# A change to a kernel

A Trainium2 kernel in raw Bass. Each change is traced through the code before it is run; then its result is given, and at the end why.

## The inputs

From the reference program:

~~~python
kernel_name = 'mk_gnn_preln_d4_gnn_r64_25ff53'
~~~

The reference program's inputs, by name, type and shape:

~~~text
x: float32 [100000, 64]
src: int32 [50000]
dst: int32 [50000]
edge_attr_32: float32 [50000, 32]
edge_weight: float32 [50000]
L1_gnn_W: float32 [64, 64]
L1_gnn_b: float32 [64]
L2_gnn_W1: float32 [64, 64]
L2_gnn_b1: float32 [64]
L2_gnn_W2: float32 [64, 64]
L2_gnn_b2: float32 [64]
L3_gnn_mW1: float32 [160, 128]
L3_gnn_mb1: float32 [128]
L3_gnn_mW2: float32 [128, 64]
L3_gnn_mb2: float32 [64]
L3_gnn_uW1: float32 [128, 128]
L3_gnn_ub1: float32 [128]
L3_gnn_uW2: float32 [128, 64]
L3_gnn_ub2: float32 [64]
~~~

## The kernel

This version passes the check below. Parts that the changes do not touch are left out, as marked.

~~~python
from contextlib import ExitStack
import concourse.bass as bass
from concourse import mybir
P = 128
N = 100000
E = 50000
D = 64
DE = 32
DH = 128
EC = -(-E // P)
T = EC + 1
ELAST = E - (P - 1) * EC
# ... lines 13 to 18 left out
W = G * D
HB = G // 2
# ... lines 21 to 28 left out
assert G == 14 and T % (2 * G) == 0 and NU % 4 == 0 and W % P == 0
# ... lines 30 to 36 left out
class Signal:
# ... lines 38 to 41 left out
    def at(self, i, key):
        if key in self.early:
            if isinstance(i, int) and i == 0:
                return self.sem, self.early.index(key) + 1
            i = i - 1
        at = self.keys.index(key) + 1
        if self.early and isinstance(i, int) and i == self.n - 1:
            at = self.late.index(key) + 1
        return self.sem, i * len(self.keys) + (len(self.early) + at)
# ... lines 51 to 54 left out
    def raise_by(self, instruction, key):
        self.check(key)
        instruction.then_inc(self.sem, 1)
# ... lines 58 to 63 left out
    def at(self, j, key):
        return self.sem, (j + (key in self.late)) * len(self.keys) + self.keys.index(key) + 1
# ... lines 66 to 68 left out
    def raise_by(self, instruction, key):
        self.check(key)
        instruction.then_inc(self.sem, 1)
# ... lines 72 to 77 left out
class Settled:
    def __init__(self, engine, passed):
        self.engine, self.passed = engine, passed
    def wait_ge(self, sem, value):
        self.engine.wait_ge(sem, value)
        if not isinstance(value, int):
            self.engine.sem_inc(self.passed, 1)
class Own:
    def __init__(self, engine, sem):
        self.engine, self.sem, self.before, self.per, self.k, self.i = engine, sem, 0, 0, 0, 0
    def start(self):
        self.before, self.k = self.k, 0
# ... lines 90 to 101 left out
def steps(engine, n, body, last_apart=False):
# ... lines 103 to 107 left out
def gnn(nc, x, src, dst, edge_attr, edge_weight, W1g, b1g, W2a, b2a, W2b, b2b, mW1, mb1, mW2, mb2, uW1, ub1,
        uW2, ub2, out):
    ctx = ExitStack()
    with ctx:
        def sb(name, shape, dt=F32):
            return ctx.enter_context(nc.sbuf_tensor(name, shape, dt))
        def sem(name):
            return ctx.enter_context(nc.semaphore(name))
# ... lines 116 to 215 left out
        ccu = [[t[:, :, :].rearrange("p g d -> p (g d)")[:, j * W:j * W + W].rearrange("p (g d) -> p g d", d=D)
                for j in range(3)] for t in cc]
        lane_x, lane_y, lane_h, lane_o = ([wide[q][:, j] for q in range(2)] for j in range(4))
        lane_v, lane_z = [ccu[q][2] for q in range(2)], zz
# ... lines 220 to 241 left out
        tp = [ctx.enter_context(nc.psum_tensor(f"tp{b}", [P, 1024], F32)) for b in range(2)]
        mm = [ctx.enter_context(nc.psum_tensor(f"mm{b}", [P, 1024], F32)) for b in range(2)]
        key_p = [*tp, mm[0]]
        lane_p = mm
        def flat(t, n=W):
            return (t if isinstance(t, bass.AP) else t[:, :, :]).rearrange("p g d -> p (g d)")[:, 0:n]
        def full(t):
            return t if isinstance(t, bass.AP) else t[:, :, :]
# ... lines 250 to 300 left out
        class Phase:
            def __init__(self, name, lns, rows_,
                         turned=None, copied=None, product=None, hidden=None, second=None,
                         taken=None, message=None, slot=None, krow=None, picked=None,
# ... lines 305 to 314 left out
                self.turned = signal("turned", turned)
                self.copied = signal("copied", copied)
# ... lines 317 to 319 left out
                self.taken = signal("taken", taken)
# ... lines 321 to 334 left out
        class Dense:
# ... lines 336 to 344 left out
            rows = Ticks(sem("dense_rows_ready"), [("h2", 0), ("h3", 1), ("h3", 0), ("h1", 1), ("h1", 0), ("h2", 1)],
                         [("h2", 0), ("h3", 1), ("h3", 0)])
            taken = Ticks(sem("dense_taken"), [("x3", 1), ("x3", 0), ("out", 1), ("x2", 1), ("out", 0), ("x2", 0)],
                          [("x3", 1), ("x3", 0), ("out", 1), ("out", 0)])
            turned = Ticks(sem("dense_turned"), [("h2", 0), ("h3", 1), ("h3", 0), ("h1", 1), ("h1", 0), ("h2", 1)],
                           [("h2", 0), ("h3", 1), ("h3", 0)])
            copied = Ticks(sem("dense_copied"), [("h2", 0), ("h3", 1), ("h3", 0), ("h1", 1), ("h1", 0), ("h2", 1)],
                           [("h2", 0), ("h3", 1), ("h3", 0)])
            product = Ticks(sem("dense_product"), [("h2", 0), ("even", 1), ("odd", 1), ("even", 0), ("h1", 1), ("odd", 0),
                                                   ("h1", 0), ("h2", 1)],
                            [("h2", 0), ("even", 1), ("odd", 1), ("even", 0), ("odd", 0)])
            hidden = Ticks(sem("dense_hidden"), [("h2", 0), ("even", 1), ("odd", 1), ("even", 0), ("odd", 0), ("h2", 1)],
                           [("h2", 0), ("even", 1), ("odd", 1), ("even", 0), ("odd", 0)])
            second = Ticks(sem("dense_second"), [("h2", 0), ("h3", 1), ("h3", 0), ("h2", 1)],
                           [("h2", 0), ("h3", 1), ("h3", 0)])
        dn = Dense
        dn_load = [sem(f"dense_loaded{q}") for q in LANES]
        per_column = [("g", b, g) for b in B2K for g in range(G)]
        per_half = [("k", b, j) for b in B2K for j in B2K]
        hops = []
        for k in range(2):
            sums = per_unit("m") if k == 0 else [("m", b, q) for b in B2K for q in range(HB)]
            f = Phase(f"hop{k}", [("l", B2K)] if k == 0 else [], per_unit("m"),
                      picked=per_half if k == 0 else None, compared=per_half,
                      merged=sums, sums=sums, slot=per_unit("i") if k == 1 else None,
                      in_free=per_unit("x") if k == 1 else None)
            f.reached = Signal(sem(f"hop{k}_reached"), per_half) if k == 0 else None
            f.key_row = Signal(sem(f"hop{k}_key_row"), per_column) if k == 0 else None
            f.counted = Signal(sem(f"hop{k}_counted"), per_column) if k == 0 else None
            f.got = [sem(f"hop{k}_gathered{b}") for b in B2K] if k == 0 else None
            f.load = [sem(f"hop{k}_loaded{b}") for b in B2K] if k == 1 else None
            f.keys = [sem(f"hop{k}_keys_loaded{b}") for b in B2K] if k == 1 else None
            f.added = sem(f"hop{k}_added") if k == 0 else [sem(f"hop{k}_added_{n}") for n in ("even", "odd")]
            hops.append(f)
        sp_ = []
        for k in range(2):
            v = per_unit("v") if k == 1 else None
            v_back = v[::-1] if k == 1 else None
            f = Phase(f"s{k}", [("l", B2K)], v_back, turned=v_back, copied=v_back, product=v, taken=v,
                      ga_free=per_unit("g")[::-1] if k == 1 else None,
                      state_ready=per_unit("x"), acc_ready=per_unit("a"))
            f.got = [sem(f"s{k}_gathered{b}") for b in B2K]
            f.load = [sem(f"s{k}_loaded{b}") for b in B2K] if k == 1 else None
            f.stored = [sem(f"s{k}_sums_stored{b}") for b in B2K]
            f.kept = [sem(f"s{k}_state_stored{b}") for b in B2K]
            sp_.append(f)
        T_EARLY = ("ef", "us", "vd", "ud", "d1", "d2", "s3", "d3", "h3", "x", "g")
        T_TURNED = per_unit("m0", "m1", "vd", "ef", "us", "ud", "u0", "u1")
        T_MLP = per_unit("m0", "m1", "us", "ud", "u0", "u1")
        tt = Phase("t", [("d1", B2K), ("d2", B2K), ("s3", B2K), ("d3", B2K)],
                   per_unit("vd", "agg", "us", "ud", "h3"),
                   turned=T_TURNED, copied=T_TURNED,
                   product=per_unit("m0", "m1", "vd", "us", "ud", "u0", "u1"),
                   hidden=T_MLP, second=T_MLP, message=per_unit("m0", "m1"),
                   taken=per_unit("vd", "us", "ud", "u0", "u1"), acc_ready=per_unit("a"),
                   in_free=per_unit("x"), gx_free=per_unit("g"), ga_free=per_unit("g"), o_ready=per_unit("o"),
                   early=T_EARLY, n=STEPS)
        tt.load = [sem(f"t_loaded{b}") for b in range(2)]
        tt.got_a = [sem(f"t_sums_gathered{b}") for b in range(2)]
        tt.load_x = [sem(f"t_nodes_loaded{b}") for b in range(2)]
        tt.kept = [sem(f"t_suffix_stored{b}") for b in range(2)]
        tt.written = [sem(f"t_rows_written{b}") for b in range(2)]
        s_border = sem("border_dve_steps")
# ... lines 408 to 414 stand in the diff
            one_pass(0, 0, True, 1, 0)
            with engine.Fori(1, STEPS) as i:
                one_pass(0, i, False, i + 1, i)
            for n in range(BETWEEN):
                one_pass(None, None, False, STEPS + 1 + n, STEPS + n, between if n == 0 else None)
            one_pass(1, 0, True, S1_AT, S1_AT - 1)
            with engine.Fori(1, S1_LOOP - last_apart) as i:
                one_pass(1, i, False, i + S1_AT, i + (S1_AT - 1))
            for i in range(S1_LOOP - last_apart, STEPS):
                j, l = S1_AT + i, S1_AT + i - 1
                idle_pass[0] = j
                one_pass(1, i, False, j if j < DSTEPS else None, l if l < DSTEPS else None)
        block = ctx.enter_context(nc.Block())
        def drow(i, b):
            if isinstance(i, int):
                return min((2 * i + b) * P * G, N - P * G)
            return (2 * i + b) * (P * G)
        def ecol(i, b):
            return (2 * i + b) * G
        def tcol(i, b):
            return (U - 1 - b) * G - 2 * G * i
        def pair_sums(b, g):
            bank = (HB * b + g // 2) % 4
            at = bank % 2 * 512 + g % 2 * D
            return tp[bank // 2][:, at:at + D]
        def added1(i, b):
            return [(s, 32 * (HB * i + (0 if b else n))) for s, n in zip(hops[1].added, (-3, -4))]
        def tunit(i, b):
            return U - 1 - b - 2 * i
        @block.sync
        def _(sp):
            after = Settled(sp, s_passed)
            n = (P - 1) * EC
            def load_edges(dst, src, edge_weight, loaded):
                for t, s in ((dst_i, dst), (src_i, src), (wt, edge_weight)):
                    sp.dma_start(t[0:P - 1, 0:EC], s[0:n].rearrange("(p c) -> p c", c=EC)).then_inc(loaded, 16)
                    sp.dma_start(t[P - 1:P, 0:ELAST], s[n:E].rearrange("(p c) -> p c", p=1)).then_inc(loaded, 16)
                sp.dma_start(nxt_i[0:P - 1, 0:EC], dst[1:n + 1].rearrange("(p c) -> p c", c=EC)).then_inc(loaded, 16)
                sp.dma_start(nxt_i[P - 1:P, 0:ELAST - 1], dst[n + 1:E].rearrange("(p c) -> p c", p=1)).then_inc(loaded, 16)
                sp.dma_start(prv_i[0:1, 1:EC], dst[0:EC - 1].rearrange("(p c) -> p c", p=1)).then_inc(loaded, 16)
                sp.dma_start(prv_i[1:P - 1, 0:EC], dst[EC - 1:n - 1].rearrange("(p c) -> p c", c=EC)).then_inc(loaded, 16)
                sp.dma_start(prv_i[P - 1:P, 0:ELAST], dst[n - 1:E - 1].rearrange("(p c) -> p c", p=1)).then_inc(loaded, 16)
                with nc.allow_non_contiguous_dma(reason="126 single keys"):
                    sp.dma_start(kn_i[0:P - 2, :], dst[EC:n].rearrange("(p c) -> p c", c=EC)[:, EC - 1:EC]).then_inc(loaded, 16)
            after.wait_ge(s_pad, 8)
            load_edges(dst, src, edge_weight, s_edges)
            after.wait_ge(s_const, 1)
            lo, hi = slice(0, D), slice(D, P)
            for o, s in ((wg[lo, 0:D], W1g), (wg[hi, D:P], W1g), (w2a[lo, 0:D], W2a), (w2a[hi, D:P], W2a),
                         (w2b[lo, 0:D], W2b), (w2b[hi, D:P], W2b), (m1[:, :], mW1[0:P, :]), (m2[:, :], mW2),
                         (u1[:, :], uW1), (u1s[lo, 0, :], uW1[0:D, :]), (u1s[hi, 1, :], uW1[0:D, :]),
                         (u2[:, :], uW2)):
                sp.dma_start(o, s).then_inc(s_weights, 16)
            for j in range(4):
                sp.dma_start(m1e[DE * j:DE * j + DE, j, :], mW1[P:P + DE, :]).then_inc(s_weights, 16)
            for j, v in enumerate((b1g, b2b, mb2, ub2)):
                for p in range(3):
                    sp.dma_start(bias_f[p:p + 1, j, :].rearrange("p (r d) -> p r d", d=D),
                                 v.rearrange("(p r d) -> p r d", p=1, r=1).broadcast_to([1, 512 // D, D])).then_inc(s_weights, 16)
            with nc.allow_non_contiguous_dma(reason="bias columns"):
                for o, v in ((bcol[lo, 0:1], b2a), (bcol[hi, 0:1], b2a), (bcol[:, 1:2], mb1), (bcol[:, 2:3], ub1)):
# ... lines 476 to 498 left out
            for u in range(U):
                i, b = u // 2, u % 2
                sp.wait_ge(hops[0].got[b], 16 * G * (i + 1))
                sp.dma_start(rows(xu)[:, ecol(i, b) * D:ecol(i, b) * D + W], flat(ga[b])).then_inc(s_kept[b], 16)
# ... lines 503 to 511 left out
            def hop_load(i, b):
                sp.dma_start(flat(hin[b]), rows(hop)[:, bass.ds(tcol(i, b) * D, W)]).then_inc(hops[1].load[b], 16)
# ... lines 514 to 529 left out
            def dense_next(j, q):
                if j is not None and not (isinstance(j, int) and j == DSTEPS - 1):
                    after.wait_ge(*dn.taken.at(j, ("x2", q)))
                    dense_load(j + 1, q)
            def dense_store(l, q):
                if l is not None:
                    after.wait_ge(*dn.taken.at(l, ("out", q)))
                    if isinstance(l, int) and l == DSTEPS - 1 and q == 0:
                        after.wait_ge(s_dense[1], 16 * DSTEPS)
                    sp.dma_start(node_rows(out, l, q), full(lane_o[q])).then_inc(s_dense[q], 16)
            def source_load(i, b):
                for t, s in ((xin, xs1), (hin, ms1)):
                    sp.dma_start(flat(t[b]), s[:, bass.ds(ecol(i, b) * D, W)]).then_inc(sp_[1].load[b], 16)
            def source_state(k, i, b):
                f, at = sp_[k], bass.ds(ecol(i, b) * D, W)
                after.wait_ge(*f.state_ready.at(i, ("x", b)))
                state, rest = ((ga, xs1), (h, ms1)) if k == 0 else ((xw, xs2), (h, hs2))
                for t, s in (state, rest):
                    sp.dma_start(s[:, at], flat(t[b])).then_inc(f.kept[b], 16)
            def source_sums(k, i, b):
                f, at = sp_[k], bass.ds(ecol(i, b) * D, W)
                after.wait_ge(*f.acc_ready.at(i, ("a", b)))
                sp.dma_start(rows(tables[k])[:, at], flat(acc[b])).then_inc(f.stored[b], 16)
            def one_pass(k, i, first, j, l, between=None):
# ... lines 554 to 557 left out
                if k == 1 and not (isinstance(i, int) and i == STEPS - 1):
                    for b in B2K:
                        after.wait_ge(*sp_[1].taken.at(i, ("v", b)))
# ... lines 561 to 573 left out
            for s in hops[1].added:
                after.wait_ge(s, 32 * HB * STEPS)
# ... lines 576 to 578 left out
            def t_load(i, b):
                at = bass.ds(tcol(i, b) * D, W)
                for t, s in ((xin, xs2), (hin, hs2), (a3, rows(tables[0])), (a4, rows(tables[1]))):
                    sp.dma_start(flat(t[b]), s[:, at]).then_inc(tt.load[b], 16)
                if not (isinstance(i, int) and i == 0):
                    after.wait_ge(*tt.gx_free.at(i - 1, ("g", b)))
                sp.dma_start(flat(gx[b]), rows(xu)[:, at]).then_inc(tt.load_x[b], 16)
                n = (P - 1) * EC
                c = tcol(i, b)
                first = isinstance(i, int) and i == 0 and b == 0
# ... lines 589 to 593 left out
            def tail(i, b, c):
                n = (P - 1) * EC
                left = ELAST - c if isinstance(c, int) else G
# ... lines 597 to 604 left out
            def t_body(i, more_steps=True):
                for b in B2K:
                    after.wait_ge(*tt.rows.at(i, ("agg", b)))
                    sp.dma_start(rows(suffix)[:, bass.ds(tcol(i, b) * D, W)].rearrange("p (g d) -> p g d", d=D),
# ... lines 609 to 636 left out
        def _(pool):
# ... lines 638 to 712 left out
            def hop0(i, more_steps=True):
                for b in B2K:
# ... lines 715 to 721 left out
                    for q in range(HB):
                        if not (isinstance(i, int) and i == 0 and b == 0 and q == 0):
                            after.wait_ge(f.added, 32 * ((2 * i + b) * HB + q))
# ... lines 725 to 747 left out
            def hop1(i, first):
                f = hops[1]
                for b in B2K:
                    after.wait_ge(*f.slot.at(i, ("i", b)))
                    for q in range(HB):
                        after.wait_ge(*f.sums.at(i, ("m", b, q)))
                        if not (first and b == 0 and q < 2):
                            after.wait_ge(f.added[(HB * b + q) % 2], 32 * (HB * i + (HB * b + q) // 2))
                        for g in (2 * q, 2 * q + 1):
                            nc.gpsimd.indirect_dma_start(
                                xu, bass.IndirectOffsetOnAxis(osl[b][:, g:g + 1], 0), acc[b][:, g, :], None,
                                bounds_check=all_max, oob_is_err=True,
                                compute_op=ALU.add).then_inc(f.added[(HB * b + q) % 2], 16)
            steps(pool, STEPS, hop1)
            for s in hops[1].added:
                after.wait_ge(s, 32 * HB * STEPS)
# ... lines 764 to 831 left out
        def _(pe):
            def turn(o, blocks, signal, key):
                for j, blk in enumerate(blocks):
                    w = blk.shape[1]
                    t = nc.tensor.transpose(o[0:w, j * P:j * P + P], blk, ident[:, :])
                signal.raise_by(t, key)
            def product(o, weights, src_, b, extra=None, signal=None, key=None):
                for c in range(0, W, 512):
                    n = min(512, W - c)
                    t = nc.tensor.matmul(o[:, c:c + n], weights, flat(src_)[:, c:c + n], start=True, stop=extra is None)
# ... lines 842 to 848 left out
            def by_row(o, sources, weights, k, signal, key):
                w = weights.shape[1]
                for n_src, src_ in enumerate(sources):
                    for c in range(0, HB * w, 512):
                        n = min(512, HB * w - c)
# ... lines 854 to 861 left out
            nc.tensor.matmul(mm[0][:, 0:1], ones[:, :], small[:, 11:12], start=True, stop=True).then_inc(s_answer, 1)
# ... lines 863 to 885 left out
            def picks(f, i, b, unit, first):
                at = bass.ds(unit * P, P)
                for j, columns in enumerate(HALF):
# ... lines 889 to 893 left out
                    for g in columns:
                        t = nc.tensor.matmul(mm[j][:, (g - columns[0]) * P:(g - columns[0] + 1) * P], pick[:, g, :],
# ... lines 896 to 910 left out
                    if g > 1:
                        pe.wait_ge(*f.counted.at(i, ("g", b, g - 2)))
                    elif b == 1:
                        pe.wait_ge(*f.counted.at(i, ("g", 0, g + G - 2)))
                    elif not first:
                        pe.wait_ge(*f.counted.at(i - 1, ("g", 1, g + G - 2)))
                    at = g % 2 * 512
                    f.key_row.raise_by(nc.tensor.matmul(tp[1][:, at:at + KEYS], reach[:, g * P:g * P + P], key_steps,
                                                        start=True, stop=True), ("g", b, g))
            def hop0(i, first=False, more_steps=True):
                f = hops[0]
                key_rows(f, i, 0, first)
                picks(f, i, 1, 2 * i + 1, first)
                if not first:
                    pe.wait_ge(*f.sums.at(i - 1, ("m", 1)))
                merges(f, i, 0, tp[0])
                key_rows(f, i, 1, first)
                if more_steps:
                    picks(f, i + 1, 0, 2 * i + 2, False)
                pe.wait_ge(*f.sums.at(i, ("m", 0)))
                merges(f, i, 1, tp[0])
            picks(hops[0], 0, 0, 0, True)
            hop0(0, first=True)
            with pe.Fori(1, STEPS - 1) as i:
                hop0(i)
            hop0(STEPS - 1, more_steps=False)
            def hop1(i, first):
                f = hops[1]
                for b in B2K:
                    pe.wait_ge(*f.rows.at(i, ("m", b)))
                    if first:
                        pe.wait_ge(*hops[0].sums.at(STEPS - 1, ("m", b)))
                    else:
                        pe.wait_ge(*f.sums.at(i - 1, ("m", b, HB - 1)))
                    for q in range(HB):
                        if q in (0, len(HALF[0]) // 2):
                            pe.wait_ge(*f.compared.at(i, ("k", b, int(q > 0))))
                        for g in (2 * q, 2 * q + 1):
                            o, mine = pair_sums(b, g), (g % 2) * P
                            alone = first and b == 0 and q == 0
                            for n in range(2):
                                t = nc.tensor.matmul(o, equal_run[:, 2 * q + n, mine:mine + P], us[b][:, 2 * q + n, :],
                                                     start=n == 0, stop=alone and n == 1)
                            if alone:
                                continue
                            if g % 2 == 0 and q:
                                pe.wait_ge(*f.sums.at(i, ("m", b, q - 1)))
                            elif g % 2 == 0 and b:
                                pe.wait_ge(*f.sums.at(i, ("m", 0, HB - 1)))
                            elif g % 2 == 0:
                                pe.wait_ge(*f.sums.at(i - 1, ("m", 1, HB - 1)))
                            passed = acc[b] if q else acc[1 - b]
                            for n in range(2):
                                c = (2 * q - 2 + n) % G
                                t = nc.tensor.matmul(o, equal_run[:, c, 2 * P + mine:3 * P + mine], passed[:, c, :],
                                                     start=False, stop=n == 1)
                        f.merged.raise_by(t, ("m", b, q))
            steps(pe, STEPS, hop1, last_apart=True)
            def dense_turn(j, n, q):
                if j is None:
# ... lines 971 to 984 stand in the diff
                    dn.product.skip(pe, (n, q), idle_pass[0])
                    return
                if n == "odd":
                    pe.wait_ge(*dn.hidden.at(j, ("even", q)))
                else:
                    pe.wait_ge(*dn.copied.at(j, ("h2" if n == "h2" else "h3", q)))
                weights = w2a[:, :] if n == "h2" else u1s[:, int(n == "odd"), :]
                product(mm[q], weights, lane_v[q], q, None, dn.product, (n, q))
            def dense_back(j, n, q):
                if j is None:
                    dn.second.skip(pe, (n, q), idle_pass[0])
                    return
                if n == "h2":
                    pe.wait_ge(*dn.hidden.at(j, ("h2", q)))
                    by_row(mm[q], [flat(lane_z[q])], w2b[:, :], B2, dn.second, (n, q))
                else:
                    pe.wait_ge(*dn.hidden.at(j, ("odd", q)))
                    by_row(mm[q], [flat(lane_z[q]), flat(lane_v[q])], u2[:, :], BU, dn.second, (n, q))
            def source_turn(i, b, first):
                f = sp_[1]
                pe.wait_ge(*f.rows.at(i, ("v", b)))
                if not first:
                    pe.wait_ge(*f.taken.at(i - 1, ("v", b)))
                turn(tp[b], [flat(us[b])[:, j * P:j * P + P] for j in range(HB)], f.turned, ("v", b))
            def source_product(i, b):
                f = sp_[1]
                pe.wait_ge(*f.copied.at(i, ("v", b)))
                by_row(tp[b], [flat(vt[b])], wg[:, :], BG, f.product, ("v", b))
            def sums_span(k):
                pe.wait_ge(*sp_[k].acc_ready.at(STEPS - 1, ("a", 1)))
# ... lines 1015 to 1020 stand in the diff
                    source_product(i, 0)
                    source_product(i, 1)
                dense_turn(l, "h2", 0)
                dense_wide(l, "h2", 0)
                dense_back(l, "h2", 0)
                if between is not None:
                    sums_span(between)
                dense_turn(l, "h3", 1)
                dense_wide(l, "even", 1)
                dense_wide(l, "odd", 1)
                dense_back(l, "h3", 1)
                dense_turn(l, "h3", 0)
                dense_turn(j, "h1", 1)
                dense_wide(l, "even", 0)
                dense_first(j, 1)
                dense_wide(l, "odd", 0)
                dense_back(l, "h3", 0)
                dense_turn(j, "h1", 0)
                dense_turn(j, "h2", 1)
                dense_first(j, 0)
                dense_wide(j, "h2", 1)
                dense_back(j, "h2", 1)
            passes(pe, one_pass, 0, 0)
            sums_span(1)
            def turn_job(i, n, blocks_of, *waits):
                for b in B2K:
                    for w in waits:
                        pe.wait_ge(*w(b))
                    turn(tp[b], blocks_of(b), tt.turned, (n, b))
            def blocks7(t):
                return lambda b: [flat(t[b])[:, j * P:j * P + P] for j in range(HB)]
            def mlp_halves(i, part, c0, weights1, weights2, k, free):
                for half in range(2):
                    n = f"{part}{half}"
                    turn_job(i, n, lambda b: [cc[b][:, half * HB + j, c0:c0 + P] for j in range(HB)],
                             lambda b: tt.rows.at(i, ("h3" if part == "m" else "agg", b)), free[half])
                    for b in B2K:
                        pe.wait_ge(*tt.copied.at(i, (n, b)))
                        product(mm[b], weights1[:, :], vt[b], b, half * HB if part == "m" else None, tt.product, (n, b))
                    for b in B2K:
                        pe.wait_ge(*tt.hidden.at(i, (n, b)))
                        by_row(tp[b], [flat(zz[b])], weights2[:, :], k, tt.second, (n, b))
            def last_pass(i, first=False, more_steps=True):
                if i is not None:
                    mlp_halves(i, "m", 0, m1, m2, BM,
                               [(lambda b: tt.taken.at(i, ("ud", b))) if first else (lambda b: tt.taken.at(i - 1, ("u1", b))),
                                lambda b: tt.message.at(i, ("m0", b))])
                if more_steps:
                    j = 0 if i is None else i + 1
                    turn_job(j, "vd", blocks7(xw), lambda b: tt.rows.at(j, ("vd", b)),
                             *([] if i is None else [lambda b: tt.message.at(i, ("m1", b))]))
                    for b in B2K:
                        pe.wait_ge(*tt.copied.at(j, ("vd", b)))
                        by_row(mm[b], [flat(vt[b])], wg[:, :], BG, tt.product, ("vd", b))
                    for b in B2K:
                        pe.wait_ge(*tt.rows.at(j, ("us", b)))
                        e = ef[b][:, :, :].rearrange("p g d -> p (g d)")
                        turn(tp[b], [e[:, c:min(c + P, G * DE)] for c in range(0, G * DE, P)], tt.turned, ("ef", b))
                    turn_job(j, "us", blocks7(us), lambda b: tt.copied.at(j, ("ef", b)))
                    for b in B2K:
                        pe.wait_ge(*tt.copied.at(j, ("us", b)))
                        pe.wait_ge(*tt.taken.at(j, ("vd", b)))
                        product(mm[b], w2a[:, :], vt[b], b, None, tt.product, ("us", b))
                    for b in B2K:
                        pe.wait_ge(*tt.hidden.at(j, ("us", b)))
                        by_row(tp[b], [flat(zz[b])], w2b[:, :], B2, tt.second, ("us", b))
                    turn_job(j, "ud", blocks7(h), lambda b: tt.rows.at(j, ("ud", b)), lambda b: tt.taken.at(j, ("us", b)))
                    for b in B2K:
                        pe.wait_ge(*tt.copied.at(j, ("ud", b)))
                        product(mm[b], w2a[:, :], vt[b], b, None, tt.product, ("ud", b))
                    for b in B2K:
                        pe.wait_ge(*tt.hidden.at(j, ("ud", b)))
                        by_row(tp[b], [flat(zz[b])], w2b[:, :], B2, tt.second, ("ud", b))
                if i is not None:
                    mlp_halves(i, "u", D, u1, u2, BU,
                               [(lambda b: tt.taken.at(i + 1, ("ud", b))) if more_steps
                                else (lambda b: tt.message.at(i, ("m1", b))),
                                lambda b: tt.taken.at(i, ("u0", b))])
# ... lines 1099 to 1104 left out
            pe.wait_ge(*tt.taken.at(STEPS - 1, ("u1", 0)))
# ... lines 1106 to 1109 left out
            nc.tensor.matmul(mm[0][:, 0:P], u1[:, :], bz[:, 0:P], start=True, stop=True).then_inc(s_bpe, 1)
# ... lines 1111 to 1114 left out
        def _(act):
# ... lines 1116 to 1124 left out
            def copy(f, i, n, after=None):
                for b in B2K:
                    act.wait_ge(*f.turned.at(i, (n, b)))
                    f.copied.raise_by(nc.scalar.copy(flat(vt[b]), tp[b][:, 0:W]), (n, b))
            def relu(f, i, n, k):
                for b in B2K:
                    act.wait_ge(*f.product.at(i, (n, b)))
                    f.hidden.raise_by(nc.scalar.activation(flat(zz[b]), mm[b][:, 0:W], ACT.Relu, bias=bcol[:, k:k + 1]),
# ... lines 1133 to 1135 left out
            act.wait_ge(s_prep, 1)
            for n in range(4):
                act.wait_ge(s_turned, n + 1)
                w = min(8, U - 8 * n) * P
                nc.scalar.copy(krow[:, 8 * n * P:8 * n * P + w], key_p[n % 3][0:G, 0:w]).then_inc(s_krow, 1)
            def hop0(i, first):
                f = hops[0]
                for b in B2K:
                    for g in range(G):
                        at = g % 2 * 512
                        act.wait_ge(*f.key_row.at(i, ("g", b, g)))
                        column = bass.ds(ecol(i, b) + g, 1)
                        nc.scalar.activation(sign_out[:, 2 * (g % 2), 0:EC], tp[1][:, at + 3:at + KEYS], ACT.Sign,
                                             bias=key_high[:, column], scale=-1.0, accum_out=at_most[b][:, g:g + 1])
                        nc.scalar.activation(sign_out[:, 2 * (g % 2) + 1, 0:EC], tp[1][:, at + 3:at + KEYS], ACT.Sign,
                                             bias=key_low[:, column], scale=-1.0, accum_out=below[b][:, g:g + 1])
                        f.counted.raise_by(nc.scalar.copy(found3[b][:, g, :], tp[1][:, at:at + 3]), ("g", b, g))
                    ln_squares(f, i, [b], "l")
                    ln_stds(f, i, [b], "l")
                    act.wait_ge(*f.merged.at(i, ("m", b)))
                    if not first:
                        act.wait_ge(f.added, 16 * G * (2 * i - 1 + b))
                    f.sums.raise_by(nc.scalar.copy(flat(acc[b]), tp[0][:, 0:W]), ("m", b))
            steps(act, STEPS, hop0)
            act.wait_ge(s_ptr, 1)
            act.wait_ge(s_ptr, 1)
            nc.scalar.activation(dis_s[:, :], tmp[:, :], ACT.Sqrt, bias=one[:, 0:1]).then_inc(s_root, 1)
            nc.scalar.activation(dis_d[:, :], cnt[:, :], ACT.Sqrt, bias=one[:, 0:1]).then_inc(s_root, 1)
            def hop1(i, first):
                f = hops[1]
                for b in B2K:
                    if first:
                        act.wait_ge(hops[0].added, 16 * G * U)
                    else:
                        for s, n in added1(i, b):
                            act.wait_ge(s, n)
                    for q in range(HB):
                        act.wait_ge(*f.merged.at(i, ("m", b, q)))
                        for g in (2 * q, 2 * q + 1):
                            act.sem_inc(s_passed, 1)
                            t = nc.scalar.activation(acc[b][:, g, :], pair_sums(b, g), ACT.Copy,
                                                     scale=keep_f[:, bass.ds(tcol(i, b) + g, 1)])
                        f.sums.raise_by(t, ("m", b, q))
            steps(act, STEPS, hop1)
            def dense_square(j, n, q):
                if j is None:
                    dn.squared.skip(act, (n, q), idle_pass[0])
                    return
                act.wait_ge(*dn.centred.at(j, (n, q)))
                dn.squared.raise_by(nc.scalar.activation(norm_s[n][q], norm_c[n][q], ACT.Square), (n, q))
            def dense_std(j, n, q):
                if j is None:
                    dn.deviation.skip(act, (n, q), idle_pass[0])
                    return
                act.wait_ge(*dn.variance.at(j, (n, q)))
                t = norm_t[n][q]
                dn.deviation.raise_by(nc.scalar.activation(t[:, 2, :], t[:, 1, :], ACT.Sqrt, bias=eps[:, 0:1],
                                                           scale=1.0 / D), (n, q))
            def dense_copy(j, n, q):
                if j is None:
# ... lines 1196 to 1202 stand in the diff
                    return
                act.wait_ge(*dn.product.at(j, (n, q)))
                o, k = (lane_v if n == "odd" else lane_z)[q], 0 if n == "h2" else 2
                dn.hidden.raise_by(nc.scalar.activation(flat(o), mm[q][:, 0:W], ACT.Relu, bias=bcol[:, k:k + 1]), (n, q))
            def source_copy(i, b):
                f = sp_[1]
# ... lines 1209 to 1214 stand in the diff
                if k == 1:
                    source_copy(i, 0)
                dense_square(j, "l1", 1)
                dense_std(l, "l2", 0)
                dense_square(l, "l3", 1)
                dense_copy(l, "h2", 0)
                dense_std(l, "l3", 1)
                dense_std(j, "l1", 1)
                dense_relu(l, "h2", 0)
                dense_square(j, "l1", 0)
                if k is not None:
                    ln_squares(sp_[k], i, [0], "l")
                dense_copy(l, "h3", 1)
                dense_relu(l, "even", 1)
                dense_square(l, "l3", 0)
                if k is not None:
                    ln_stds(sp_[k], i, [0], "l")
                dense_relu(l, "odd", 1)
                dense_std(j, "l1", 0)
                if k is not None:
                    ln_squares(sp_[k], i, [1], "l")
                dense_std(l, "l3", 0)
                dense_copy(l, "h3", 0)
                dense_copy(j, "h1", 1)
                if k is not None:
                    ln_stds(sp_[k], i, [1], "l")
                dense_relu(l, "even", 0)
                dense_relu(l, "odd", 0)
                dense_square(j, "l2", 1)
                dense_std(j, "l2", 1)
                dense_copy(j, "h1", 0)
                dense_copy(j, "h2", 1)
                dense_relu(j, "h2", 1)
            passes(act, one_pass, None, 0)
            def last_pass(i, first=False, more_steps=True):
                j = 0 if i is None else i + 1
                if i is not None:
                    for half in range(2):
                        n = f"m{half}"
                        copy(tt, i, n)
                        if more_steps and half == 0:
                            ln_squares(tt, j, B2K, "d1")
                        relu(tt, i, n, 1)
                        if more_steps and half == 0:
                            ln_stds(tt, j, B2K, "d1")
                        for b in B2K:
                            act.wait_ge(*tt.second.at(i, (n, b)))
                            o = us[b][:, half * HB:half * HB + HB, :].rearrange("p g d -> p (g d)")
                            tt.message.raise_by(nc.scalar.copy(o, tp[b][:, 0:HB * D]), (n, b))
                elif more_steps:
                    ln_squares(tt, j, B2K, "d1")
                    ln_stds(tt, j, B2K, "d1")
                if more_steps:
                    copy(tt, j, "vd")
                    for b in B2K:
                        act.wait_ge(*tt.turned.at(j, ("ef", b)))
                        nc.scalar.copy(eft[b][:, 0:3 * P], tp[b][:, 0:3 * P])
                        tt.copied.raise_by(nc.scalar.copy(eft[b][0:D, 3 * P:4 * P], tp[b][0:D, 3 * P:4 * P]), ("ef", b))
                    copy(tt, j, "us")
                    ln_squares(tt, j, B2K, "d2")
                    relu(tt, j, "us", 0)
                    ln_stds(tt, j, B2K, "d2")
                    copy(tt, j, "ud")
# ... lines 1278 to 1280 left out
                if i is not None:
                    for b in B2K:
                        if not first:
                            act.wait_ge(tt.written[b], 16 * G * i)
                        tt.acc_ready.raise_by(nc.scalar.copy(flat(acc[b]), flat(x3[b])), ("a", b))
                    copy(tt, i, "u0")
                    relu(tt, i, "u0", 2)
                    copy(tt, i, "u1")
# ... lines 1289 to 1300 left out
        def _(dve):
# ... lines 1302 to 1307 left out
            for t in (wg, w2a, w2b, bias_f, u1s, m1e, *eft):
                link(V.memset(t if isinstance(t, bass.AP) else t[:, :] if len(t.shape) == 2 else t[:, :, :], 0.0))
# ... lines 1310 to 1319 left out
            link(V.tensor_copy(unsorted_i[:, :], mm[0][:, 0:1]))
# ... lines 1321 to 1478 left out
            def compare(own, f, i, b, dups_too):
                for j, columns in enumerate(HALF):
                    dve.wait_ge(*f.picked.at(i, ("k", b, j)))
                    for g in columns:
                        o = g - g % 2 - columns[0]
                        keys, mine = mm[j][:, o * P:o * P + 2 * P], key_slot[b][:, g:g + 1]
# ... lines 1485 to 1493 left out
            def hop0(i, first):
                f = hops[0]
                own.step(i)
                for b in B2K:
# ... lines 1498 to 1502 left out
                    for j, columns in enumerate(HALF):
                        dve.wait_ge(*f.picked.at(i, ("k", b, j)))
                        n = len(columns) * P
                        f.reached.raise_by(V.tensor_scalar(reach[:, columns[0] * P:columns[0] * P + n], mm[j][:, 0:n],
# ... lines 1507 to 1557 left out
            def hop1(i, first):
# ... lines 1559 to 1561 left out
                for b in B2K:
# ... lines 1563 to 1565 left out
                    else:
                        dve.wait_ge(*f.merged.at(i - 1, ("m", b, HB - 1)))
# ... lines 1568 to 1582 left out
                    for q in range(HB):
# ... lines 1584 to 1586 left out
                        if q == HB - 1:
                            dve.wait_ge(*f.merged.at(i, ("m", b, 0)))
                            if not (isinstance(i, int) and tunit(i, b) == 0):
# ... lines 1590 to 1594 left out
                        for g in (2 * q, 2 * q + 1):
                            here, there = 2 * q * P, (2 * q + 2) % G * P
                            next_keys = (key_row_of[b] if q < HB - 1 else key_row_of[1 - b])[:, there:there + 2 * P]
                            V.tensor_scalar(equal_run[:, g, 0:2 * P], key_row_of[b][:, here:here + 2 * P],
                                            key_slot[b][:, g:g + 1], None, ALU.is_equal)
                            if q == HB - 1 and isinstance(i, int) and tunit(i, b) == 0:
# ... lines 1601 to 1616 left out
            for s in hops[1].added:
                dve.wait_ge(s, 32 * HB * STEPS)
            marks = {}
            norm_x = {"l1": lane_x, "l2": lane_y, "l3": lane_y}
            def dense_mean(own, j, n, q):
# ... lines 1622 to 1625 left out
                else:
                    dve.wait_ge(*dn.taken.at(j, ("x2" if n == "l2" else "x3", q)))
                marks[n, q] = own.did(V.tensor_reduce(norm_t[n][q][:, 0, :], norm_x[n][q], X, ALU.add))
            def dense_centre(own, j, n, q):
                if j is None:
                    dn.centred.skip(dve, (n, q), idle_pass[0])
# ... lines 1632 to 1636 left out
            def dense_spread(j, n, q):
                if j is None:
                    dn.variance.skip(dve, (n, q), idle_pass[0])
# ... lines 1640 to 1647 left out
            def dense_normal(own, j, n, q):
                key = "h" + n[1], q
                if j is None:
                    dn.rows.skip(dve, key, idle_pass[0])
                    return
                own.wait(marks[n, q])
                if n == "l1" and not (isinstance(j, int) and j == 0):
                    dve.wait_ge(*dn.turned.at(j - 1, ("h3", q)))
                by = norm_t[n][q][:, 3, :].unsqueeze(2).broadcast_to([P, G, D])
                dn.rows.raise_by(V.scalar_tensor_tensor(lane_h[q], norm_c[n][q], 0.0, by, ALU.max, ALU.mult), key)
            def dense_add(j, n, q):
                if j is None:
                    dn.taken.skip(dve, (n, q), idle_pass[0])
                    return
                if n == "x2":
                    dve.wait_ge(*dn.product.at(j, ("h1", q)))
                    ins = V.tensor_tensor(flat(lane_y[q]), flat(lane_x[q]), mm[q][:, 0:W], ALU.add)
                elif n == "x3":
                    dve.wait_ge(*dn.second.at(j, ("h2", q)))
                    ins = V.tensor_tensor(flat(lane_y[q]), flat(lane_y[q]), mm[q][:, 0:W], ALU.add)
                else:
                    dve.wait_ge(*dn.second.at(j, ("h3", q)))
                    if not (isinstance(j, int) and j == 0):
                        dve.wait_ge(s_dense[q], 16 * j)
                    ins = V.tensor_tensor(lane_o[q].rearrange("p (g s) d -> p s g d", s=2),
                                          lane_y[q].rearrange("p (g s) d -> p s g d", s=2),
                                          mm[q][:, :].rearrange("p (s c) -> p s c", s=2)[:, :, 0:HB * D]
                                          .rearrange("p s (g d) -> p s g d", d=D), ALU.add)
                dn.taken.raise_by(ins, (n, q))
# ... lines 1677 to 1685 left out
            def source_add(i, b, first):
# ... lines 1687 to 1690 left out
                f.taken.raise_by(V.tensor_tensor(flat(xw[b]), flat(xin[b]), tp[b][:, 0:W], ALU.add), ("v", b))
            def source_mean(own, k, i, b):
                f = sp_[k]
                own.wait((f.got[b], 16 * G * (i + 1)) if k == 0 else f.taken.at(i, ("v", b)))
# ... lines 1695 to 1739 left out
            def one_pass(k, i, first, j, l, between=None):
                in_loop = k is not None and not (k == 1 and isinstance(i, int) and i >= S1_LOOP)
# ... lines 1742 to 1824 left out
            def last_pass(i, first=False, more_steps=True):
# ... lines 1826 to 1831 left out
                def take_update(half):
                    for b in B2K:
# ... lines 1834 to 1836 left out
                        at = slice(half * HB, half * HB + HB)
                        tt.taken.raise_by(V.tensor_tensor(acc[b][:, at, :], acc[b][:, at, :],
                                                          tp[b][:, 0:HB * D].rearrange("p (g d) -> p g d", d=D), ALU.add),
# ... lines 1840 to 1859 left out
                if more_steps:
# ... lines 1861 to 1870 left out
                    for b in B2K:
                        dve.wait_ge(*tt.product.at(j, ("vd", b)))
                        xm[b] = raised(tt.taken, j, ("vd", b), V.tensor_tensor(flat(xd[b]), flat(gx[b]), mm[b][:, 0:W], ALU.add))
# ... lines 1874 to 1881 left out
                    for b in B2K:
                        dve.wait_ge(*tt.second.at(j, ("us", b)))
                        xs[b] = raised(tt.taken, j, ("us", b),
                                       V.tensor_tensor(flat(us[b]), flat(xin[b]), tp[b][:, 0:W], ALU.add))
# ... lines 1886 to 1890 left out
                    for b in B2K:
                        dve.wait_ge(*tt.second.at(j, ("ud", b)))
                        xm[b] = raised(tt.taken, j, ("ud", b), V.tensor_tensor(flat(xd[b]), flat(xd[b]), tp[b][:, 0:W], ALU.add))
# ... lines 1894 to 1910 left out
                if more_steps:
                    def h3_free(q):
                        if i is not None:
                            dve.wait_ge(*tt.turned.at(i, ("u1", q)))
# ... lines 1915 to 1922 left out
                else:
                    take_update(1)
                    for b in B2K:
                        dve.wait_ge(*tt.taken.at(i, ("u1", b)))
# ... lines 1927 to 1937 left out
            V.tensor_scalar(bz[:, P:2 * P], mm[0][:, 0:P], bcol[:, 2:3], 0.0, ALU.add, ALU.max).then_inc(s_border, 1)
# ... lines 1939 to 1960 left out
~~~

## The check

Each version is built for the chip and then run in the instruction-level simulator with its race detector on. The run must end, and the outputs must be finite and agree with the reference within bounds. A version can fail by a data race, a semaphore race, a deadlock, NaN or inf, wrong values, a read of memory that it has not written, or a refusal by the build. The simulator fills memory that was never written with NaN and refuses most reads of bytes that still belong to an earlier tile.

## Change 1, to the kernel above

~~~diff
--- before.py
+++ after.py
@@ -408,7 +408,7 @@
         s_bpe = sem("border_products")
         S1_AT = 1 + STEPS + BETWEEN
         S1_LOOP = DSTEPS - S1_AT
-        idle_pass = [0]
+        idle_pass, turned_bank = [0], [mm]
         def passes(engine, one_pass, between, last_apart):
             idle_pass[0] = 0
             one_pass(None, None, False, 0, None)
@@ -971,14 +971,14 @@
                     dn.turned.skip(pe, (n, q), idle_pass[0])
                     return
                 pe.wait_ge(*dn.rows.at(j, (n, q)))
-                if n == "h1" and not (isinstance(j, int) and j == 0):
-                    pe.wait_ge(*dn.taken.at(j - 1, ("out", q)))
-                turn(mm[q], [flat(lane_h[q])[:, c * P:c * P + P] for c in range(HB)], dn.turned, (n, q))
+                turn(turned_bank[0][q], [flat(lane_h[q])[:, c * P:c * P + P] for c in range(HB)], dn.turned, (n, q))
             def dense_first(j, q):
                 if j is None:
                     dn.product.skip(pe, ("h1", q), idle_pass[0])
                     return
                 pe.wait_ge(*dn.copied.at(j, ("h1", q)))
+                if not (isinstance(j, int) and j == 0):
+                    pe.wait_ge(*dn.taken.at(j - 1, ("out", q)))
                 by_row(mm[q], [flat(lane_v[q])], wg[:, :], BG, dn.product, ("h1", q))
             def dense_wide(j, n, q):
                 if j is None:
@@ -1015,6 +1015,7 @@
                 pe.wait_ge(s_head, 16 * (k + 3))
                 span(k, acc[1][:, EC - 1 - T + G, :], hsum[:, :])
             def one_pass(k, i, first, j, l, between=None):
+                turned_bank[0] = mm if k == 1 else tp
                 if k == 1:
                     source_turn(i, 1, first)
                     source_turn(i, 0, first)
@@ -1196,7 +1197,7 @@
                     dn.copied.skip(act, (n, q), idle_pass[0])
                     return
                 act.wait_ge(*dn.turned.at(j, (n, q)))
-                dn.copied.raise_by(nc.scalar.copy(flat(lane_v[q]), mm[q][:, 0:W]), (n, q))
+                dn.copied.raise_by(nc.scalar.copy(flat(lane_v[q]), turned_bank[0][q][:, 0:W]), (n, q))
             def dense_relu(j, n, q):
                 if j is None:
                     dn.hidden.skip(act, (n, q), idle_pass[0])
@@ -1209,6 +1210,7 @@
                 act.wait_ge(*f.turned.at(i, ("v", b)))
                 f.copied.raise_by(nc.scalar.copy(flat(vt[b]), tp[b][:, 0:W]), ("v", b))
             def one_pass(k, i, first, j, l, between=None):
+                turned_bank[0] = mm if k == 1 else tp
                 if k == 1:
                     source_copy(i, 1)
                 dense_square(l, "l2", 0)
~~~

### Trace

1. The hunks, in order.
   - Shared list: `turned_bank = [mm]` is added next to `idle_pass`.
   - PE `dense_turn`: it writes `turned_bank[0][q]`, and the "h1" wait on `dn.taken.at(j - 1, ("out", q))` is removed.
   - PE `dense_first`: that wait is added before `by_row(mm[q], ...)`.
   - PE `one_pass`: the bank becomes `mm if k == 1 else tp`.
   - ACT `dense_copy`: it reads `turned_bank[0][q]`.
   - ACT `one_pass`: it uses the same selection.

2. Do writer and reader agree on the bank? Both engines' `one_pass` set the list from the same `k`, at build time, before their own dense calls. Each `Fori` body has one constant `k`. Pass (None) uses tp, k=0 uses tp, the BETWEEN passes use tp, and k=1 uses mm, on both engines. `tp` and `mm` have the same shape, [P, 1024] F32, and 7 blocks of 128 give 896 columns. The operands are legal: PE writes PSUM and ACT reads it.

3. Is tp free when the dense work starts? Hop 1 left pair sums there, read by ACT. DVE runs `for s in hops[1].added: dve.wait_ge(s, 32 * HB * STEPS)` before its dense part. Those adds follow `f.sums`, which ACT raises after reading. PE's first h1 turn needs DVE's `dn.rows`, so the chain closes.

4. Can one tp turn overwrite another before ACT copies it?
   - h1 to h2: `dense_first` waits for copied h1, then raises the product; "x2" needs that product, and rows h2 follows x2.
   - h2 to h3: `dense_wide` waits for copied h2, then hidden, second, x3 and rows h3.
   - h3 of l to h1 of j: `dense_wide(l, "even", 1)` stands before `dense_turn(j, "h1", 1)`, and even 0 before h1 0; each waits for copied h3.

   Every reuse is ordered.

5. Is tp clear when k becomes 1? `source_turn(0, 1, True)` has no taken wait. The preceding pass ended with `dense_wide(j, "h2", 1)`, which waited for the copy of tp[1]; `dense_first(j, 0)` had waited for the copy of tp[0]. This is closed. `sums_span(0)` runs between h2 and h3 in a tp pass; the PSUM its `span` uses is left out, so nothing is concluded.

6. Does the lost wait expose lane_v? `dense_back(l, "h3", q)` reads lane_v[q], and ACT's h1 copy overwrites it. The copy waits for turned h1, raised by a transpose issued after that matmul. The Trainium skill's TensorE page states that matmuls start and complete in program order, so this order holds.

7. Is mm[q] protected in the tp passes? DVE's "out" add reads mm[q]. PE's next write there is `by_row` in `dense_first`, behind the moved wait. For j=1 it waits for out of 0; for j=0 there is nothing to await. This holds.

8. Is mm[q] protected when k == 1? Take i=1, j=S1_AT+1, l=j-1. `dense_back(l, "h3", 1)` writes mm[1] and raises second. DVE's "out" for l then reads `mm[q][:, :]`, 448 columns from column 0 and 448 from column 512. PE continues through `dense_turn(l, "h3", 0)` to `dense_turn(j, "h1", 1)`, which transposes into mm[1], columns 0 to 895. The only wait left is `dn.rows.at(j, ("h1", 1))`. The taken wait comes later, in `dense_first`, after the bank has been overwritten.

9. Could rows h1 imply that "out" is done? `dense_normal` for l1 waits for its own mark and for `dn.turned.at(j - 1, ("h3", q))`. Turned h3 precedes even, odd and second of that same l, so it precedes "out". Only a DVE program order placing out before normal l1 could cover it, and those `one_pass` lines are left out. The printed dependencies allow h1 rows early: ACT does `dense_std(j, "l1", 1)` before `dense_copy(l, "h3", 1)`.

10. Lane 0 is tighter: `dense_turn(j, "h1", 0)` comes directly after `dense_back(l, "h3", 0)`, into the mm[0] that "out" 0 must still read. By the skill's PSUM page a TensorE write and a VectorE read of one bank and quadrant at once also collide.

11. Deadlock: the moved wait comes later on PE than before, and out of l depends on `dense_back(l, "h3", q)`, earlier on PE for both lanes. No cycle appears.

12. The tp passes look sound. In the k == 1 passes no printed line orders the h1 transpose into mm[q] after the DVE read for "out". The forecast is an unordered PSUM access there, with the unseen DVE order the one thing that could close it.

Verdict before the run: it fails with a data race (chance of passing: 24 in 100).

### Result

The version failed with a data race.

~~~text
PsumBankConflict: PSUM bank conflict (core 0): PE WRITE(mm1) and the earlier DVE READ(mm1) both use PSUM bank 6, partitions 0-31, and nothing orders them: the earlier instruction is DVE instruction #3928 and engine PE is only synchronized with DVE instructions through #3927.
Prior Instruction I-11535 : DVE TensorTensor wait:S[dense_rows_stored1]>=256 out=[dt.float32@wide_set+6272:[[7168, 128], [64, 2], [128, 7], [1, 64]]] in=[dt.float32@wide_set+4480:[[7168, 128], [64, 2], [128, 7], [1, 64]], dt.float32@mm1_set:[[1024, 128], [512, 2], [1, 448]]] op=AluOpType.add  update:S[dense_taken]++1
Current Instruction I-4829 :  PE Matmult wait:S[dense_rows_ready]>=106 out=[dt.float32@mm1_set:[[1024, 128], [1, 128]]] in=[dt.float32@ident_set:[[128, 128], [1, 128]], dt.float32@wide_set+5376:[[7168, 128], [1, 128]]] start_tensor_calc=True stop_tensor_calc=True is_transpose=True tile_size=(128, 128) tile_position=(0, 0) 
~~~

## Trying a fix

Step 8 found this fault. The PE transpose into `mm1` waiting for `dense_rows_ready` 106 = 6·17 + 4 is ("h1", 1) of j = 17; the DVE add reading `mm1` behind `dense_rows_stored1` 256 = 16·16 is "out" of 16. `dense_turn` needs its wait back wherever the bank is `mm`; step 10's lane 0 included.

~~~diff
--- before.py
+++ after.py
@@ -972,4 +972,6 @@
                     return
                 pe.wait_ge(*dn.rows.at(j, (n, q)))
+                if n == "h1" and turned_bank[0] is mm:
+                    pe.wait_ge(*dn.taken.at(j - 1, ("out", q)))
                 turn(turned_bank[0][q], [flat(lane_h[q])[:, c * P:c * P + P] for c in range(HB)], dn.turned, (n, q))
             def dense_first(j, q):
~~~

With k == 1 both lanes again wait for "out" of j - 1 before the transpose, at the place where the original waited, so no new cycle arises. The tp passes keep the later wait in `dense_first`; its repeat with k == 1 is harmless. No j of 0 meets the new line. The risk left is tp: the left-out `span` may use it, though the run came past those passes to j = 17 without complaint. That favours a pass. Chance of passing: 88 in 100.

The patched version passed the check.

The run confirms that restoring the wait for `mm` cures the conflict while all tp passes, those with `k` None included, keep the later wait. It does not prove every tp access on other inputs, and the patched version was not run on a chip. The patch gives up the later wait only with k == 1, where the one in `dense_first` is now redundant. No other printed place needs mending.

## Why change 1 failed

The deciding rule comes from the check's message: two engines' uses of one PSUM bank and quadrant must be ordered. In the original kernel the "out" wait before `turn` kept the h1 transpose off `mm[q]` until DVE had read it.

A chip could give wrong results too: the Trainium skill's PSUM page says a TensorE write and a VectorE read in one bank and quadrant at the same time raise `PSUM_COLLISION` and spoil the data. Without overlap, the transpose could still destroy the sums before the add reads them.

The trace in hindsight. The forecast was right, and step 8 decided it. Step 9 left the DVE order open because its lines are left out; the result settles it, since nothing ordered the DVE add before the transpose. Step 5 says the preceding pass "ended with `dense_wide(j, "h2", 1)`"; its last dense call is `dense_back(j, "h2", 1)`, though the copied wait it relies on still stands before that. Lane 0, in step 10, was not reported; the patched version puts the same wait before both lanes' transposes into `mm`. The doubt in step 5 about `sums_span` and `tp` rested on left-out lines and is not settled by the message, but the patched version keeps `tp` in all those passes and passed the check.

To carry over. When a wait is moved past a PSUM write because that write goes to another bank, check every mode in which the bank choice still selects the old one, and whether a remaining wait covers its last reader there.
